# A change to a kernel

A Trainium2 kernel in Tile for eight cores. Each change is traced through the code before it is run; then its result is given, and at the end why.

## The inputs

From the reference program:

~~~python
kernel_name = 'mk_conv_preact_d1_conv_nhwc128_r4_3df941'
_drawn_inputs = setup_float32
def setup_float32(seed: int=0):
    np.random.seed(seed)
    _w = jnp.asarray
    def _rec_inputs():
        import jax
        import jax.numpy as jnp
        _gk = jax.random.key(0)
        x = -0.0003957 + 1 * jax.random.normal(jax.random.fold_in(_gk, 1), (32, 56, 56, 32), jnp.float32)
        return x
    x = _rec_inputs()
    def _L0_conv_setup():
        import jax, jax.numpy as jnp
        import numpy as np
        M_FILTERS = 5
        key = jax.random.key(0)
        ks = jax.random.split(key, 5)
        X = jax.random.normal(ks[0], (32, 56, 56, 32), dtype=jnp.float32)
        W = jax.random.normal(ks[1], (3, 3, 32, 32), dtype=jnp.float32) * 0.1
        beta = jax.random.normal(ks[2], (3,), dtype=jnp.float32)
        v = jax.random.normal(ks[3], (3,), dtype=jnp.float32) * 0.1
        bias = jax.random.normal(ks[4], (3,), dtype=jnp.float32) * 0.1
        return {'X': X, 'W': W, 'beta': beta, 'v': v, 'bias': bias, 'stride': 1}
    _L0_conv_all = _L0_conv_setup()
    _L0_conv_in = {k: v for k, v in _L0_conv_all.items() if k in ('W', 'beta', 'v', 'bias')}
    del _L0_conv_all
    return {'x': x, 'L0_conv_W': _L0_conv_in['W'], 'L0_conv_beta': _L0_conv_in['beta'], 'L0_conv_v': _L0_conv_in['v'], 'L0_conv_bias': _L0_conv_in['bias']}
def setup_float32(seed=0):
    import zlib
    import numpy as np
    out = dict(_drawn_inputs(seed))
    spreads = {}
    factors = {'L0_conv_bias': 34.0}
    for name, (base, spread) in spreads.items():
        noise = np.random.default_rng([zlib.crc32(name.encode()), seed]).standard_normal(out[name].shape)
        drawn = base * np.exp(spread * noise) if base else spread * noise
        out[name] = jnp.asarray(drawn.astype(out[name].dtype))
    for name, factor in factors.items():
        out[name] = (out[name] * factor).astype(out[name].dtype)
    return out
def setup_inputs():
    return {k: jnp.asarray(v).astype(jnp.bfloat16) for k, v in setup_float32(0).items()}
~~~

## The kernel

This version passes the check below.

~~~python
import ml_dtypes
import numpy as np
from concourse import mybir
from concourse.libnrt import PhysicalAddress, get_dma_mask_from_physical, logical_to_physical_core_id
H = 56
C = 32
HW = 28 * C
NB = 7
RP = 112
SLOT = {-1: 0, 6: 1, 7: 8, **{j: j + 2 for j in range(6)}}
ORDER = (6, 0, 1, 2, 3, 4, 5)
NW = 9216.0
NPIX = float(H * H)
EPS = 1e-5 * NPIX / 4
def input_shard_spec():
    return {"x": (("core_a", "core_b", "hbm"), None, None, None)}
def _const_table():
    p = np.arange(128)
    dl = (p[:, None] % 32 == p[None, :] % 32).astype(np.float32)
    g = p // 32
    ident = (p[:, None] == np.arange(128)[None, :]).astype(np.float32)
    smul = np.array([-1.0, -0.5, 0.5, 1.0])[g][:, None]
    coefn = np.array([[-1, 0, 0, 0, 1], [1, -1, 0, 0, 0], [0, 0, 1, -1, 0], [0, 0, 0, 1, -1]])[g]
    coefs = np.array([[2, 0, 0, 0, 2], [-2, 2, 0, 0, 0], [0, 0, -2, 2, 0], [0, 0, 0, -2, 2]])[g]
    sel = np.array([[-1, 0, 0, 0, -1], [1, -1, 0, 0, 0], [0, 0, 1, -1, 0], [0, 0, 0, 1, -1]])[g] * 0.5
    rows = np.array([[0, 0.5, -0.5, 0, 0], [0, 1, -1, 0, 0], [0, -2, 2, 0, 0], [0, 0, 0, 0, 144],
                     [0, 0, 0, 0, -2]])
    rows = np.tile(rows.reshape(1, -1), (128, 1))
    t = np.concatenate([smul, coefn, coefs, sel, rows, ident, dl], 1).astype(np.float32)
    return t.astype(ml_dtypes.bfloat16)
def kernel(tc, ins, outs):
    nc = tc.nc
    bf, f32 = mybir.dt.bfloat16, mybir.dt.float32
    OP, AF, ET = mybir.AluOpType, mybir.ActivationFunctionType, mybir.EngineType
    x, out = ins["x"], outs[0]
    w = ins["L0_conv_W"]
    xi = x.rearrange("i h (s w) c -> i (h s) (w c)", s=2)
    ov = out.rearrange("(r i) h (s w) c -> i (h s) r (w c)", r=8, s=2)
    V, A, T, P = nc.vector, nc.scalar, nc.tensor, nc.gpsimd
    tab = _const_table()
    chunks = (((0, 3), (3, 7), (7, 11), (11, 15), (15, 19), (19, 28)),
              ((0, 7), (7, 11), (11, 15), (15, 19), (19, 23), (23, 28)),
              ((0, 7), (7, 11), (11, 15), (15, 23), (23, 28)), ((0, 7), (7, 15), (15, 23), (23, 28)))
    stores = (((0, 11), (11, 19), (19, 28)),) * 2 + (((0, 15), (15, 28)),) * 2
    with tc.sbuf_pool(name="cst", bufs=1) as cst, tc.sbuf_pool(name="wrk", bufs=2) as wrk, \
            tc.psum_pool(name="pp", bufs=1) as pp:
        def bank(k, shape, dt=f32, name="ps"):
            return pp.tile(shape, dt, name=name, tag=f"b{k}")
        def ctile(shape, dt, name):
            return cst.tile(shape, dt, name=name)
        xs = [ctile([128 if i == 0 else RP, HW], bf, f"x{i}") for i in range(4)]
        wc = ctile([128, 72], bf, "wc")
        wq = ctile([128, 3, 3, C], bf, "wq")
        wi = ctile([128, 3, 3, C], bf, "wi")
        ct = ctile([128, tab.shape[1]], bf, "ct")
        par = ctile([128, 3, 3], bf, "par")
        St = [ctile([128, NB + 2, 116], bf, f"St{i}") for i in range(4)]
        land = [ctile([RP, 8, HW], bf, f"land{i}") for i in range(4)]
        one1 = ctile([128, 1], f32, "one1")
        oneb = ctile([128, 1], bf, "oneb")
        epst = ctile([128, 1], f32, "epst")
        onw = ctile([128, 128], f32, "onw")
        zb = ctile([128, 512], bf, "zb")
        Wt = ctile([128, 3, 6, C], bf, "Wt")
        G = ctile([128, 128], f32, "G")
        NI = ctile([128, 128], bf, "NI")
        BD = ctile([128, 3, 128], bf, "BD")
        SMUL = ct[:, 0:1]
        CN, CS, SEL, SELC, CCN, CCS, KN, KW = (ct[:, 1 + 5 * k:6 + 5 * k] for k in range(8))
        I128 = ct[:, 41:169]
        ident = ct[:RP, 41:41 + RP]
        DL = ct[:, 169:297]
        wqf = wq[:].rearrange("p a b o -> p (a b o)")
        def manual():
            return tc.manual_schedule(engines={ET.PE, ET.DVE, ET.Activation, ET.Pool, ET.SP})
        def kp(i):
            return 128 if i == 0 else RP
        with manual():
            def load(i):
                nc.sync.dma_start(out=xs[i][:RP], in_=xi[i])
            tabd = nc.inline_tensor(tab, name="ctab")
            wif = wi[:].rearrange("p a b o -> p (a b o)").bitcast(f32)
            P.memset(wif[32:64], 0.0)
            P.memset(wif[64:128], 0.0)
            V.memset(xs[0][:].bitcast(f32), 0.0)
            V.memset(zb[:].bitcast(f32), 0.0)
            V.memset(one1[:], 1.0)
            A.activation(out=one1[:], in_=one1[:], func=AF.Sqrt)
            nc.sync.dma_start(out=wc[:], in_=w.rearrange("a b i o -> (a b i o)").rearrange("(p f) -> p f", p=128))
            nc.sync.dma_start(out=ct[:], in_=tabd[:])
            nc.sync.dma_start(out=wi[:32].rearrange("i a b o -> i (a b) o"), in_=w.rearrange("a b i o -> i (a b) o"))
            load(0)
            for k, n in ((1, "L0_conv_v"), (0, "L0_conv_beta"), (2, "L0_conv_bias")):
                nc.sync.dma_start(out=par[:, k], in_=ins[n][:].partition_broadcast(128))
            for i in range(1, 4):
                load(i)
            V.memset(onw[:], 1.0 / NW)
            V.memset(oneb[:], 1.0)
            V.memset(epst[:], 1e-5)
            P.memset(Wt[:], 0.0)
            for i, t in enumerate(St):
                P.memset(t[:, :, 0:2], 0.0)
                P.memset(t[:, :, 114:116], 0.0)
                P.memset(t[:, 0], 0.0)
                P.memset(t[:, 8], 0.0)
                if i == 0:
                    P.tensor_scalar(out=G[:], in0=DL, scalar1=1.0 / NPIX, scalar2=None, op0=OP.mult)
            hv = ctile([128, 3], f32, "hv")
            nbs, bbs = ctile([128, 1], f32, "nbs"), ctile([128, 1], f32, "bbs")
            bb = ctile([128, 2, 3], f32, "bb")
            warm = bank(0, [128, 512], name="warm")
            def spin(n, cols):
                for _ in range(n):
                    T.matmul(warm[:, :cols], zb[:, :128], zb[:, :cols], start=True, stop=True)
            wacc = ctile([128, 2], f32, "wacc")
            wscr = ctile([128, 2, 72], f32, "wscr")
            spin(15, 128)
            V.tensor_scalar(out=wscr[:, 0], in0=wc[:], scalar1=1.0, scalar2=0.0, op0=OP.mult, op1=OP.add,
                            accum_out=wacc[:, 0:1])
            A.activation(out=wscr[:, 1], in_=wc[:], func=AF.Square, accum_out=wacc[:, 1:2])
            pw0 = bank(1, [128, 2], name="pw0")
            T.matmul(pw0[:], onw[:], wacc[:], start=True, stop=True)
            def gram(i, b):
                g = bank(b, [128, 128], name="g")
                for j in range(NB):
                    blk = xs[i][:, j * 128:(j + 1) * 128]
                    T.matmul(g[:, :128], blk, blk, start=j == 0, stop=j == NB - 1)
                return g
            def sums(i, b):
                g = bank(b, [128, 1], name="gs")
                for j in range(NB):
                    T.matmul(g[:], xs[i][:, j * 128:(j + 1) * 128], oneb[:kp(i)], start=j == 0, stop=j == NB - 1)
                return g
            xT = [ctile([128, NB, RP], bf, f"xT{i}") for i in range(4)]
            sx = [ctile([128, 3], f32, f"sx{i}") for i in range(4)]
            mm = [ctile([128, 3], f32, f"m{i}") for i in range(4)]
            tn = [ctile([128, 3], f32, f"tn{i}") for i in range(4)]
            def turn(i, b, k0=0, k1=NB):
                pt = bank(b, [128, k1 - k0, RP], bf, name="pt")
                for k in range(k0, k1):
                    j = ORDER[k]
                    T.transpose(pt[:, k - k0], xs[i][:, j * 128:(j + 1) * 128], ct[:kp(i), 41:41 + RP])
                return pt
            def keep(i, pt):
                A.activation(out=xT[i][:].rearrange("p k r -> p (k r)"), in_=pt[:].rearrange("p k r -> p (k r)"),
                             func=AF.Copy, accum_out=sx[i][:, 0:1])
                if i > 1:
                    A.mul(out=sx[i][:, 2:3], in_=sx[i][:, 0:1], mul=-1.0)
            def diag(i, g):
                scr = wrk.tile([128, 128], bf, name="scr", tag="scr")
                V.scalar_tensor_tensor(out=scr[:], in0=g[:], scalar=EPS, in1=NI[:], op0=OP.add, op1=OP.mult,
                                       accum_out=sx[i][:, 1:2])
            def group(i, b):
                if i == 1:
                    P.tensor_scalar(out=sx[i][:, 2:3], in0=sx[i][:, 0:1], scalar1=-1.0, scalar2=None, op0=OP.mult)
                pg = bank(b, [128, 3], name="pg")
                T.matmul(pg[:], G[:], sx[i][:], start=True, stop=True)
                return pg
            def thr_a(i, pg):
                V.tensor_scalar(out=mm[i][:, 0:1], in0=pg[:, 0:1], scalar1=pg[:, 2:3], scalar2=pg[:, 1:2],
                                op0=OP.mult, op1=OP.max)
            def thr_c(i, pg):
                A.activation(out=mm[i][:, 2:3], in_=pg[:, 1:2], func=AF.Sqrt, bias=mm[i][:, 0:1], scale=-1.0)
            def thr_d(i, pg):
                V.tensor_scalar(out=tn[i][:], in0=hv[:], scalar1=mm[i][:, 2:3], scalar2=pg[:, 0:1], op0=OP.mult,
                                op1=OP.add)
            def above(i, j0, j1, mid=None):
                u = [wrk.tile([128, j1 - j0, RP], bf, name=f"c{k}", tag=f"c{k}{j0}{j1}") for k in range(3)]
                for k in range(3):
                    if mid:
                        mid(k)
                    V.tensor_scalar(out=u[k][:], in0=xT[i][:, j0:j1], scalar1=tn[i][:, k:k + 1], scalar2=None,
                                    op0=OP.is_gt)
                return u
            def steps(i, j0, j1):
                u = [wrk.tile([128, j1 - j0, RP], bf, name=f"u{k}", tag=f"u{k}{j0}{j1}") for k in range(3)]
                for k in range(3):
                    V.tensor_scalar(out=u[k][:], in0=xT[i][:, j0:j1], scalar1=tn[i][:, k:k + 1],
                                    scalar2=b2[:, k:k + 1], op0=OP.is_gt, op1=OP.mult)
                return u
            def levels(i, j0, j1):
                Sd = St[i]
                u = steps(i, j0, j1)
                t = wrk.tile([128, j1 - j0, RP], bf, name="u3", tag=f"u3{j0}{j1}")
                V.scalar_tensor_tensor(out=t[:], in0=u[0][:], scalar=nbs[:], in1=u[1][:], op0=OP.add, op1=OP.add)
                V.tensor_tensor(out=Sd[:, j0 + 1:j1 + 1, 2:114], in0=t[:], in1=u[2][:], op=OP.add)
            def blend(u, j0, j1, b):
                ps = bank(b, [128, j1 - j0, RP], name="ps")
                for k in range(3):
                    T.matmul(ps[:], BD[:, k], u[k][:, j0:j1], start=k == 0, stop=k == 2)
                return ps
            def put(ps, Sd, j0, j1, eng=A):
                o = Sd[:, j0 + 1:j1 + 1, 2:114]
                if eng is A:
                    A.activation(out=o, in_=ps[:], func=AF.Identity, bias=nbs[:], scale=1.0)
                else:
                    V.tensor_scalar(out=o, in0=ps[:], scalar1=nbs[:], scalar2=None, op0=OP.add)
            def side(Sd, slot, h):
                return Sd[:, slot, 2:114].rearrange("p (r s) -> p r s", s=2)[:, :, h]
            def halo_a(Sd, copy=V.tensor_copy):
                copy(out=side(Sd, 0, 1), in_=side(Sd, SLOT[6], 0))
            def halo_b(Sd, copy=V.tensor_copy):
                copy(out=side(Sd, 8, 0), in_=side(Sd, SLOT[0], 1))
            def conv(i, a, b, bk):
                pc = bank(bk, [RP, 512], name="pc")
                n = (b - a) * C
                T.matmul(pc[:, :n], ident, xs[i][:RP, a * C:b * C], start=True, stop=False)
                todo = []
                for dy in range(3):
                    for j in range(-1, NB + 1):
                        lo, hi = max(a, 4 * j - 1), min(b, 4 * j + 5)
                        if lo < hi:
                            todo.append((dy, j, lo, hi))
                for k, (dy, j, lo, hi) in enumerate(todo):
                    p0 = lo - (4 * j - 1)
                    T.matmul(pc[:, (lo - a) * C:(hi - a) * C], St[i][:, SLOT[j], 2 * dy:2 * dy + RP],
                             Wt[:, dy, p0:p0 + hi - lo, :], start=False, stop=k == len(todo) - 1)
                return pc
            def evac(pc, i, a, b):
                A.activation(out=land[i][:, 0, a * C:b * C], in_=pc[:, :(b - a) * C], func=AF.Identity, bias=kc[:RP],
                             scale=1.0)
            pwq = bank(2, [128, 288], name="pwq")
            T.matmul(pwq[:], DL, wi[:].rearrange("p a b o -> p (a b o)"), start=True, stop=True)
            spin(3, 128)
            g0 = gram(0, 3)
            gs0 = sums(0, 4)
            pt0 = turn(0, 5, 0, 4)
            mean = ctile([128, 1], f32, "mean")
            nvar = ctile([128, 1], f32, "nvar")
            std = ctile([128, 1], f32, "std")
            tk = ctile([128, 1], f32, "tk")
            bins, cc_, nz = ctile([128, 2, 5], f32, "bins"), ctile([128, 2, 5], f32, "cc_"), ctile([128, 4], f32, "nz")
            sg, sgc = ctile([128, 3, 3, C], bf, "sg"), ctile([32, 3, 3, C], bf, "sgc")
            zscr = ctile([128, 360], bf, "zscr")
            V.tensor_scalar(out=NI[:], in0=I128, scalar1=-1.0, scalar2=None, op0=OP.mult)
            V.tensor_scalar(out=cc_[:, 1], in0=KW, scalar1=wacc[:, 0:1], scalar2=None, op0=OP.mult)
            V.tensor_scalar(out=nvar[:], in0=pw0[:, 0:1], scalar1=pw0[:, 0:1], scalar2=pw0[:, 1:2],
                            op0=OP.mult, op1=OP.subtract)
            V.tensor_copy(out=mean[:], in_=pw0[:, 0:1])
            A.activation(out=std[:], in_=nvar[:], func=AF.Sqrt, scale=-1.0)
            A.copy(out=wqf, in_=pwq[:])
            V.scalar_tensor_tensor(out=zscr[:, 288:], in0=wc[:], scalar=mean[:], in1=wc[:], op0=OP.is_gt, op1=OP.mult,
                                   accum_out=nz[:, 3:4])
            V.tensor_scalar(out=tk[:], in0=SMUL, scalar1=std[:], scalar2=mean[:], op0=OP.mult, op1=OP.add)
            A.activation(out=wscr[:, 0], in_=wc[:], func=AF.Sign, scale=-1.0, bias=mean[:], accum_out=nz[:, 2:3])
            V.scalar_tensor_tensor(out=cc_[:, 1], in0=CCS, scalar=nz[:, 3:4], in1=cc_[:, 1], op0=OP.mult, op1=OP.add)
            A.activation(out=sg[:].rearrange("p a b o -> p (a b o)"), in_=wqf, func=AF.Sign, scale=-1.0, bias=tk[:],
                         accum_out=nz[:, 0:1])
            V.scalar_tensor_tensor(out=zscr[:, :288], in0=wqf, scalar=tk[:], in1=wqf, op0=OP.is_gt, op1=OP.mult,
                                   accum_out=nz[:, 1:2])
            P.tensor_copy(out=cc_[:, 0], in_=KN)
            P.tensor_scalar(out=cc_[:, 0, 1:3], in0=CCN[:, 1:3], scalar1=nz[:, 2:3], scalar2=None, op0=OP.mult)
            for k in range(3):
                P.tensor_scalar(out=BD[:, k], in0=I128, scalar1=par[:, 0, k:k + 1], scalar2=2.0, op0=OP.mult,
                                op1=OP.mult)
            V.scalar_tensor_tensor(out=bins[:, 1], in0=CS, scalar=nz[:, 1:2], in1=cc_[:, 1], op0=OP.mult, op1=OP.add)
            diag(0, g0)
            A.copy(out=sx[0][:, 0:1], in_=gs0[:])
            A.mul(out=sx[0][:, 2:3], in_=gs0[:], mul=-1.0)
            V.scalar_tensor_tensor(out=bins[:, 0], in0=CN, scalar=nz[:, 0:1], in1=cc_[:, 0], op0=OP.mult, op1=OP.add)
            A.activation(out=sgc[:].rearrange("p a b o -> p (a b o)"), in_=wqf[:32], func=AF.Sign, scale=-1.0,
                         bias=mean[:32])
            b2 = ctile([128, 3], f32, "b2")
            V.tensor_scalar(out=hv[:], in0=par[:, 1], scalar1=-1.0, scalar2=0.5, op0=OP.mult, op1=OP.add)
            V.tensor_scalar(out=bb[:, 1], in0=par[:, 0], scalar1=-1.0, scalar2=0.0, op0=OP.mult, op1=OP.add,
                            accum_out=nbs[:])
            V.scalar_tensor_tensor(out=bb[:, 0], in0=par[:, 0], scalar=1.0, in1=par[:, 2], op0=OP.mult, op1=OP.mult,
                                   accum_out=bbs[:])
            pg0 = group(0, 2)
            pn = bank(1, [128, 2, 5], name="pn")
            T.matmul(pn[:], onw[:], bins[:], start=True, stop=True)
            A.copy(out=xT[0][:, 0:4], in_=pt0[:])
            ptb = turn(0, 0, 4, 7)
            pt1 = turn(1, 6)
            g1 = gram(1, 3)
            g2 = gram(2, 4)
            rr, ff, al = ctile([128, 5], f32, "rr"), ctile([128, 5], f32, "ff"), ctile([128, 2], f32, "al")
            fs = ctile([128, 2, 5], f32, "fs")
            Dm, Dc = ctile([128, 128], bf, "Dm"), ctile([32, 128], bf, "Dc")
            kc = ctile([128, 1], f32, "kc")
            thr_a(0, pg0)
            V.reciprocal(rr[:], pn[:, 0])
            V.tensor_tensor(out=ff[:], in0=pn[:, 1], in1=rr[:], op=OP.mult)
            P.tensor_tensor(out=kc[:], in0=ff[:, 4:5], in1=bbs[:], op=OP.mult)
            V.tensor_scalar(out=b2[:], in0=par[:, 0], scalar1=2.0, scalar2=None, op0=OP.mult)
            V.scalar_tensor_tensor(out=fs[:, 0], in0=ff[:], scalar=1.0, in1=SEL, op0=OP.mult, op1=OP.mult,
                                   accum_out=al[:, 0:1])
            V.scalar_tensor_tensor(out=fs[:, 1], in0=ff[:], scalar=1.0, in1=SELC, op0=OP.mult, op1=OP.mult,
                                   accum_out=al[:, 1:2])
            thr_c(0, pg0)
            A.copy(out=xT[0][:, 4:], in_=ptb[:])
            V.tensor_scalar(out=Dm[:], in0=DL, scalar1=al[:, 0:1], scalar2=None, op0=OP.mult)
            thr_d(0, pg0)
            V.tensor_scalar(out=Dc[:], in0=DL[:32], scalar1=al[:32, 1:2], scalar2=None, op0=OP.mult)
            keep(1, pt1)
            pw = bank(1, [128, 3, 3, C], name="pw")
            T.matmul(pw[:], Dm[:], sg[:, :, ::-1], start=True, stop=False)
            T.matmul(pw[:], Dc[:], sgc[:, :, ::-1], start=False, stop=True)
            u = above(0, 0, 4)
            for q in range(4):
                r = slice(32 * q, 32 * q + 32)
                A.copy(out=Wt[r, :, q:q + 3], in_=pw[r])
            ps0 = bank(7, [128, 2, RP], name="ps0")
            ps1 = bank(2, [128, 2, RP], name="ps1")
            for k in range(3):
                T.matmul(ps0[:], BD[:, k], u[k][:, 0:2], start=k == 0, stop=k == 2)
                T.matmul(ps1[:], BD[:, k], u[k][:, 2:4], start=k == 0, stop=k == 2)
            pt2 = turn(2, 5)
            ub = []
            def mid(k):
                if k == 1:
                    diag(1, g1)
                    put(ps0, St[0], 0, 2, V)
                elif k == 2:
                    halo_a(St[0])
            u = above(0, 4, 7, mid)
            pg = group(1, 3)
            put(ps1, St[0], 2, 4)
            keep(2, pt2)
            thr_a(1, pg)
            thr_c(1, pg)
            def out(i, k, b, mid=None):
                c = chunks[i][k]
                pc = conv(i, *c, b)
                if mid:
                    mid()
                evac(pc, i, *c)
            ps = bank(6, [128, 3, RP], name="ps")
            for k in range(3):
                if k == 2:
                    out(0, 0, 0)
                T.matmul(ps[:], BD[:, k], u[k][:], start=k == 0, stop=k == 2)
            put(ps, St[0], 4, 7, V)
            out(0, 1, 1)
            out(0, 2, 7)
            thr_d(1, pg)
            halo_b(St[0])
            ua = above(1, 0, 4)
            out(0, 3, 2)
            out(0, 4, 0)
            diag(2, g2)
            pg = group(2, 3)
            psa = blend(ua, 0, 4, 5)
            ub = above(1, 4, 7)
            thr_a(2, pg)
            thr_c(2, pg)
            thr_d(2, pg)
            put(psa, St[1], 0, 4)
            halo_a(St[1], A.copy)
            out(0, 5, 1)
            levels(2, 0, 7)
            halo_a(St[2])
            halo_b(St[2])
            out(1, 0, 2)
            out(1, 1, 0)
            psb = blend(ub, 0, 3, 6)
            put(psb, St[1], 4, 7)
            halo_b(St[1], A.copy)
            g3 = gram(3, 4)
            pt3 = turn(3, 5)
            diag(3, g3)
            out(1, 2, 7, lambda: keep(3, pt3))
            out(1, 3, 2)
            out(1, 4, 0)
            pg = group(3, 3)
            out(1, 5, 1)
            thr_a(3, pg)
            thr_c(3, pg)
            thr_d(3, pg)
            levels(3, 0, 7)
            halo_a(St[3])
            halo_b(St[3])
            n = 0
            for i in range(2, 4):
                for k in range(len(chunks[i])):
                    out(i, k, (7, 2, 0, 1)[n % 4])
                    n += 1
        sends = [[[(c[0] * C, c[1] * C) for c in chunks[i] if a <= c[0] < b] for a, b in stores[i]] for i in range(4)]
        pieces = [(i, st[0][0], st[-1][1], st) for i in range(4) for st in sends[i]]
        with tc.collective(replica_groups=[list(range(8))], shared_outs=[t[:, 1:] for t in land], sems=len(pieces)) as cc:
            for arm in tc.SwitchCoreId([ET.Pool, ET.SP], n=512):
                r = arm.logical % 8
                me = arm.pa.phys
                if r == 0:
                    cc.wait_entry_barrier(synchronizes=[t[:, 1:] for t in land])
                    srcs = [logical_to_physical_core_id(arm.logical + s, arm.node_id_4, trn_type="TRN2")
                            for s in range(1, 8)]
                    inc = sum(bin(get_dma_mask_from_physical(s, me)).count("1") for s in srcs)
                    for k, (i, f0, f1, st) in enumerate(pieces):
                        cc.wait_inc(cc.sems[k], inc * len(st), acquire=[land[i][:, 1:, f0:f1]])
                        nc.sync.dma_start(out=ov[i, :, :, f0:f1], in_=land[i][:, :, f0:f1])
                else:
                    dst = logical_to_physical_core_id(arm.logical - r, arm.node_id_4, trn_type="TRN2")
                    pa = PhysicalAddress.from_phys(dst, node_id=arm.node_id_4)
                    m = get_dma_mask_from_physical(me, dst)
                    for k, (i, _, _, st) in enumerate(pieces):
                        for f0, f1 in st:
                            cc.remote_dma(land[i][:, r, f0:f1], land[i][:, 0, f0:f1], remote_sem=cc.sems[k],
                                          pid=pa.pnc, routing_id=pa.rid, dma_engine_mask=m)
~~~

## The check

Each version is built for the chip and then run in the instruction-level simulator with its race detector on. The run must end, and the outputs must be finite and agree with the reference within bounds. A version can fail by a data race, a semaphore race, a deadlock, NaN or inf, wrong values, a read of memory that it has not written, or a refusal by the build. The simulator fills memory that was never written with NaN and refuses most reads of bytes that still belong to an earlier tile. Tile gives a tile its slot at its first write; tiles of one tag take their slots in the order in which the code first writes them, while other ready work may be reordered; a deadlock over slots is found when the kernel is built.

## Change 1, to the kernel above

~~~diff
--- before.py
+++ after.py
@@ -38,7 +38,7 @@
     ov = out.rearrange("(r i) h (s w) c -> i (h s) r (w c)", r=8, s=2)
     V, A, T, P = nc.vector, nc.scalar, nc.tensor, nc.gpsimd
     tab = _const_table()
-    chunks = (((0, 3), (3, 7), (7, 11), (11, 15), (15, 19), (19, 28)),
+    chunks = (((0, 3), (3, 7), (7, 11), (11, 15), (15, 19), (19, 23), (23, 28)),
               ((0, 7), (7, 11), (11, 15), (15, 19), (19, 23), (23, 28)),
               ((0, 7), (7, 11), (11, 15), (15, 23), (23, 28)), ((0, 7), (7, 15), (15, 23), (23, 28)))
     stores = (((0, 11), (11, 19), (19, 28)),) * 2 + (((0, 15), (15, 28)),) * 2
@@ -216,9 +216,12 @@
                     T.matmul(pc[:, (lo - a) * C:(hi - a) * C], St[i][:, SLOT[j], 2 * dy:2 * dy + RP],
                              Wt[:, dy, p0:p0 + hi - lo, :], start=False, stop=k == len(todo) - 1)
                 return pc
-            def evac(pc, i, a, b):
-                A.activation(out=land[i][:, 0, a * C:b * C], in_=pc[:, :(b - a) * C], func=AF.Identity, bias=kc[:RP],
-                             scale=1.0)
+            def evac(pc, i, a, b, eng=A):
+                o, p = land[i][:, 0, a * C:b * C], pc[:, :(b - a) * C]
+                if eng is A:
+                    A.activation(out=o, in_=p, func=AF.Identity, bias=kc[:RP], scale=1.0)
+                else:
+                    V.tensor_scalar(out=o, in0=p, scalar1=kc[:RP], scalar2=None, op0=OP.add)
             pwq = bank(2, [128, 288], name="pwq")
             T.matmul(pwq[:], DL, wi[:].rearrange("p a b o -> p (a b o)"), start=True, stop=True)
             spin(3, 128)
@@ -306,64 +309,68 @@
                 T.matmul(ps0[:], BD[:, k], u[k][:, 0:2], start=k == 0, stop=k == 2)
                 T.matmul(ps1[:], BD[:, k], u[k][:, 2:4], start=k == 0, stop=k == 2)
             pt2 = turn(2, 5)
-            ub = []
+            pg1 = []
             def mid(k):
                 if k == 1:
                     diag(1, g1)
+                    pg1.append(group(1, 3))
                     put(ps0, St[0], 0, 2, V)
                 elif k == 2:
                     halo_a(St[0])
+                    thr_a(1, pg1[0])
             u = above(0, 4, 7, mid)
-            pg = group(1, 3)
             put(ps1, St[0], 2, 4)
+            pg = pg1[0]
+            thr_c(1, pg)
             keep(2, pt2)
-            thr_a(1, pg)
-            thr_c(1, pg)
-            def out(i, k, b, mid=None):
+            diag(2, g2)
+            thr_d(1, pg)
+            def out(i, k, b, mid=None, eng=A):
                 c = chunks[i][k]
                 pc = conv(i, *c, b)
                 if mid:
                     mid()
-                evac(pc, i, *c)
+                evac(pc, i, *c, eng)
             ps = bank(6, [128, 3, RP], name="ps")
             for k in range(3):
                 if k == 2:
-                    out(0, 0, 0)
+                    out(0, 0, 0, eng=V)
                 T.matmul(ps[:], BD[:, k], u[k][:], start=k == 0, stop=k == 2)
             put(ps, St[0], 4, 7, V)
             out(0, 1, 1)
             out(0, 2, 7)
-            thr_d(1, pg)
+            ua = above(1, 0, 4)
             halo_b(St[0])
-            ua = above(1, 0, 4)
             out(0, 3, 2)
             out(0, 4, 0)
-            diag(2, g2)
-            pg = group(2, 3)
             psa = blend(ua, 0, 4, 5)
             ub = above(1, 4, 7)
+            put(psa, St[1], 0, 4)
+            halo_a(St[1], A.copy)
+            out(0, 5, 1)
+            out(0, 6, 7)
+            psb = blend(ub, 0, 3, 6)
+            put(psb, St[1], 4, 7)
+            halo_b(St[1], A.copy)
+            out(1, 0, 2)
+            out(1, 1, 0)
+            pg = group(2, 3)
             thr_a(2, pg)
             thr_c(2, pg)
             thr_d(2, pg)
-            put(psa, St[1], 0, 4)
-            halo_a(St[1], A.copy)
-            out(0, 5, 1)
-            levels(2, 0, 7)
+            levels(2, 0, 4)
             halo_a(St[2])
+            levels(2, 4, 7)
             halo_b(St[2])
-            out(1, 0, 2)
-            out(1, 1, 0)
-            psb = blend(ub, 0, 3, 6)
-            put(psb, St[1], 4, 7)
-            halo_b(St[1], A.copy)
+            out(1, 2, 1)
+            out(1, 3, 7)
             g3 = gram(3, 4)
             pt3 = turn(3, 5)
             diag(3, g3)
-            out(1, 2, 7, lambda: keep(3, pt3))
-            out(1, 3, 2)
-            out(1, 4, 0)
+            keep(3, pt3)
+            out(1, 4, 2)
+            out(1, 5, 0)
             pg = group(3, 3)
-            out(1, 5, 1)
             thr_a(3, pg)
             thr_c(3, pg)
             thr_d(3, pg)
@@ -373,7 +380,7 @@
             n = 0
             for i in range(2, 4):
                 for k in range(len(chunks[i])):
-                    out(i, k, (7, 2, 0, 1)[n % 4])
+                    out(i, k, (1, 7, 2, 0)[n % 4])
                     n += 1
         sends = [[[(c[0] * C, c[1] * C) for c in chunks[i] if a <= c[0] < b] for a, b in stores[i]] for i in range(4)]
         pieces = [(i, st[0][0], st[-1][1], st) for i in range(4) for st in sends[i]]
@@ -382,13 +389,17 @@
                 r = arm.logical % 8
                 me = arm.pa.phys
                 if r == 0:
+                    for i, _, f1, _ in pieces[:2]:
+                        f0 = 0 if f1 == pieces[0][2] else pieces[0][2]
+                        nc.sync.dma_start(out=ov[i, :, 0, f0:f1], in_=land[i][:, 0, f0:f1])
                     cc.wait_entry_barrier(synchronizes=[t[:, 1:] for t in land])
                     srcs = [logical_to_physical_core_id(arm.logical + s, arm.node_id_4, trn_type="TRN2")
                             for s in range(1, 8)]
                     inc = sum(bin(get_dma_mask_from_physical(s, me)).count("1") for s in srcs)
                     for k, (i, f0, f1, st) in enumerate(pieces):
                         cc.wait_inc(cc.sems[k], inc * len(st), acquire=[land[i][:, 1:, f0:f1]])
-                        nc.sync.dma_start(out=ov[i, :, :, f0:f1], in_=land[i][:, :, f0:f1])
+                        r0 = 1 if k < 2 else 0
+                        nc.sync.dma_start(out=ov[i, :, r0:, f0:f1], in_=land[i][:, r0:, f0:f1])
                 else:
                     dst = logical_to_physical_core_id(arm.logical - r, arm.node_id_4, trn_type="TRN2")
                     pa = PhysicalAddress.from_phys(dst, node_id=arm.node_id_4)
~~~

### Trace

1. The diff, hunk by hunk.
 - `chunks[0]`: (19,28) is split into (19,23) and (23,28).
 - `evac` gains `eng`, with a VectorE form that reads PSUM and `kc[:RP]`.
 - `ub = []` is dropped. `mid` now also issues `group(1, 3)` and `thr_a(1)`. `thr_c(1)` moves before `keep(2)`, and `diag(2, g2)` and `thr_d(1)` move before the convs.
 - `out(0,0)` evacuates on V. `above(1,0,4)` precedes `halo_b(St[0])`. St[1]'s puts precede group 2. `levels(2)` splits into (0,4) and (4,7). Banks for images 1 to 3 are rotated, and `out(0,6,7)` is new.
 - The root core gets two early stores of row 0, and the later stores of pieces 0 and 1 begin at row 1.

2. Chunk indices. Does the split still partition the columns and match its sends? For stores[0], `a <= c[0] < b` gives (0,11): (0,3),(3,7),(7,11); (11,19): two; (19,28): (19,23),(23,28). The pieces are therefore (0,0,352), (0,352,608), (0,608,896) for image 0, and 3+3+2+2 = 10 in all. Piece 2 now has `len(st)` 2. Each sender loops over the same `st` twice on `cc.sems[2]`, and the root waits for `inc * len(st)`. Both sides derive from one list, so the count agrees.

3. New conv reads. (19,23): j=4 covers 15..21 and j=5 covers 19..25, while j=6 starts at 23 and is out. Slots 6 and 7 come from `put(ps, St[0], 4, 7, V)`, which writes slots 5 to 7. (23,28): j=5, 6 and 7, in slots 7, 1 and 8. Slot 8 is `halo_b(St[0])`, issued before `out(0,3)`. Slot 1 is from `put(ps0)`. The first matmul with the identity covers all 128 or 160 columns with `start=True`, and every later one is a subrange inside the same bank, so accumulation is well seeded.

4. `evac` on V. `out(0,0,0, eng=V)` reads `pc[:, :96]` fp32 in PSUM, adds a [112,1] fp32 scalar and writes bf16 in SBUF. The Trainium skill's PSUM page lets VectorE read PSUM, and only one tensor input is there. `kc` is written by the earlier `P.tensor_tensor(out=kc[:]...)`. Legal and written.

5. Does that V evacuation form a cycle? V waits for conv(0,0) on PE. That conv needs slots 0 and 2: `put(ps0, ..., V)` and `halo_a(St[0])` are earlier on V. `Wt` comes from earlier A copies. Bank 0's former tile `ptb` was read by the earlier `A.copy(out=xT[0][:, 4:]...)`. PE then runs the k=2 blend, whose `u[2]` is also earlier on V. The next V item, `put(ps...)`, follows. No loop.

6. `mid`. At k=1 V runs `diag(1, g1)`, then PE takes bank 3 for pg1. g1's last reader is that diag, so the slot frees first. `sx[1]` column 0 is from `keep(1, pt1)`, column 1 from diag and column 2 from the Pool multiply inside `group`. At k=2 `thr_a(1, pg1[0])` waits on PE. Ahead of the group matmul PE holds the ps0/ps1 blends and `turn(2,5)`, whose inputs and banks were served earlier. `pg1[0]` exists because k=1 ran first. `thr_c(1)` on A then waits for `mm[1]`, and `thr_d(1)` on V for A. Before `thr_c`, A has only `put(ps1)` and older work, so the chain is acyclic.

7. `diag(2, g2)` early: g2 (bank 4) was filled by `gram(2, 4)` long before. It writes `sx[2][:,1:2]`, while `keep(2)` writes columns 0 and 2. `group(2,3)` comes later and reads all three. Bank 3 is then free, since pg1's last read `thr_d(1)` precedes it in code.

8. Remaining banks, in first-write order.
 - Bank 5: pt0, pt2, psa, pt3. keep(2) precedes psa, and `put(psa)` precedes `turn(3,5)`.
 - Bank 6: pt1, ps, psb. `put(ps)` precedes psb.
 - Bank 4: gs0, then g2, then g3 after diag(2).
 - Conv banks run 0,1,7,2,0,1,7 for image 0, then 2,0,1,7,2,0, then 1,7,2,0 repeating. Each reuse is four convs after the previous one, whose evac was issued immediately.
 - Bank 2's first conv, out(0,3), follows ps1, read by `put(ps1)`. Bank 7's first conv, out(0,2), follows ps0, read in `mid`.
 Every freeing reader precedes the next writer in code, so no slot waits on something behind it.

9. Image 1's reorder. out(1,0) over (0,7) reads j=-1, 0, 1, in slots 0, 2, 3, from `put(psa)` and `halo_a(St[1], A.copy)`, both earlier. Slots 5 to 7 and 8 come from psb and `halo_b`, now also before out(1,0). `ua` keeps tags c*04 with two slots, and image 0's users of those tags are blends already issued.

10. `levels(2, 0, 4)` then `halo_a` then `levels(2, 4, 7)`. The first writes slots 1 to 4 (j = 6, 0, 1, 2), so slot 1 exists for `halo_a` and slot 2 for `halo_b`. The second writes slots 5 to 7 and leaves 0 and 8 alone. New tags add 4 × 2 × (896 + 672) = 12,544 B per partition. land at 57,344 B is the largest item and the total is near 115 KB, far under the roughly 208 KiB the Trainium skill's SBUF page gives as usable.

11. `group(3)`: `keep(3, pt3)` and `diag(3, g3)` precede it, and bank 3's pg2 was last read by `thr_d(2)`. `St[3]` still uses levels(0,7). Closed.

12. Early stores. For piece 0 `f1 == 352` gives f0 = 0; for piece 1 f0 = 352 and f1 = 608. The source `land[0][:, 0, f0:f1]` is row 0, written locally by the V and A evacs, a tracked dependency. The later stores with `r0 = 1` take rows 1 to 7, so destinations in `ov` are disjoint and together cover all eight rows; for k ≥ 2 row 0 is still included.

13. Does issuing them before `cc.wait_entry_barrier` break the handshake? The shared buffers are `t[:, 1:]`, and the senders write only `land[i][:, r, f0:f1]` with `r` from 1 to 7, so no remote write can hit what the stores read. The stores wait only on local evacs, which depend on no peer; a later root cannot close a cycle with the senders. The barrier's internals are not printed, but nothing visible demands it come first in the arm.

14. Weighing: no fault followed from the places traced. The riskiest new access is the store of `land[0][:, 0, f0:f1]` ahead of the entry barrier, closed by the senders' rows `r` from 1 to 7 and the `r0 = 1` split. The next is the bank-3 reuse inside `mid`, closed by `diag(1, g1)` standing directly before `group(1, 3)`. The forecast is that the version ends with correct values.

Verdict before the run: it passes the check (chance of passing: 84 in 100).

### Result

The version passed the check.

## Why change 1 passed

A near version deadlocked:

~~~text
concourse.bass_interp.DeadlockException: Deadlock detected!
Tile pg_357 (needed by I-358, InstMatmult from kernel.py::157) is waiting for a slot of tag 'b3' of pool 'pp' (bufs=1); all of that tag's slots are held by g_291.
If the tiles on a line above must be live at the same time, raise bufs= for their tag or give some of them another tag.
Core 0, ins I-364, InstTensorScalarPtr from kernel.py::151 deadlocked waiting for instruction I-358, InstMatmult from kernel.py::157 to complete in instruction I-364
Core 0, ins I-365, InstTensorScalarPtr from kernel.py::197 deadlocked waiting for instruction I-364, InstTensorScalarPtr from kernel.py::151 to start in instruction I-365
[cut]
~~~

From that version to this one:

~~~diff
--- before.py
+++ after.py
@@ -310,14 +310,16 @@
                 T.matmul(ps1[:], BD[:, k], u[k][:, 2:4], start=k == 0, stop=k == 2)
             pt2 = turn(2, 5)
-            pg = group(1, 3)
+            pg1 = []
             def mid(k):
                 if k == 1:
                     diag(1, g1)
+                    pg1.append(group(1, 3))
                     put(ps0, St[0], 0, 2, V)
                 elif k == 2:
                     halo_a(St[0])
-                    thr_a(1, pg)
+                    thr_a(1, pg1[0])
             u = above(0, 4, 7, mid)
             put(ps1, St[0], 2, 4)
+            pg = pg1[0]
             thr_c(1, pg)
             keep(2, pt2)
~~~

The bank-3 reuse for image 1 could most easily have broken. `bank(b, ...)` gives tag `b3` one slot (`bufs=1`). `g1 = gram(1, 3)` holds it until its last reader, `diag(1, g1)`, and `pg` from `group(1, 3)` needs the same slot. The passing version writes `diag(1, g1)` directly before `pg1.append(group(1, 3))`, so g1 is read and released before pg's first write.

The near version called `group(1, 3)` before `above(0, 4, 7, mid)`, hence before the diag. The message says `pg_357`, needed by matmul I-358, waits for `b3`, held by `g_291`. I-364 waits for I-358 to complete. Its line, `kernel.py::151`, is the `V.scalar_tensor_tensor` of `diag`, and line 157 is the matmul of `group`; the diag writes `sx[i][:, 1:2]`, which the group matmul had been ordered to read first. So matmul waits for diag and diag for matmul. I-365, from line 197, the VectorE form in `put`, is `put(ps0, ..., V)` and only queues behind.

The rule, from the message and the check's text: a one-slot tag's next tile waits for the old tile's readers, so none of those readers may wait for the next tile's writer. Tile found this at build, so no program reached a chip. The early stores are safe in the code: they read row 0, while the senders write only `land[i][:, r, f0:f1]` with `r` from 1 to 7.

The trace in hindsight. Step 6 decided it: diag before group frees the slot, and `sx[1]` column 1 is then also written before the group matmul reads it. Step 14 names the same line, though it ranks the early store first.

One number is false: step 10 says "the total is near 115 KB". `cst` and `wrk` add to 123,658 B per partition before padding (88,650 plus 35,008), still far below about 208 KiB.

Step 13 rested on the unprinted internals of `wait_entry_barrier`. The pass settles, for the simulator, the early stores, the split levels and the bank rotation.

To carry over. When a tile of a one-slot PSUM tag is created earlier in a reordering, check that the last reader of the tag's previous tile is written in the code before it, and that the moved matmul's operand columns are already written there.
